# A change to a kernel

A Trainium2 kernel in raw Bass. Each change is traced through the code before it is run; then its result is given, and at the end why.

## The inputs

The reference program's inputs, by name, type and shape:

~~~text
L0_attn_x: float32 [2, 1024, 512]
L0_attn_wq: float32 [512, 512]
L0_attn_bq: float32 [512]
L0_attn_wk: float32 [512, 512]
L0_attn_bk: float32 [512]
L0_attn_wv: float32 [512, 512]
L0_attn_bv: float32 [512]
L0_attn_wo: float32 [512, 512]
L0_attn_bo: float32 [512]
L0_ffn_W_router: float32 [512, 8]
L0_ffn_W_gate: float32 [512, 1376]
L0_ffn_W_up: float32 [512, 1376]
L0_ffn_W_down: float32 [1376, 512]
L0_ffn_sA_gate: float32 [512, 8]
L0_ffn_sB_gate: float32 [8, 1376]
L0_ffn_sA_up: float32 [512, 8]
L0_ffn_sB_up: float32 [8, 1376]
L0_ffn_sA_down: float32 [1376, 8]
L0_ffn_sB_down: float32 [8, 512]
L0_ffn_A_gate: float32 [8, 512, 8]
L0_ffn_B_gate: float32 [8, 8, 1376]
L0_ffn_A_up: float32 [8, 512, 8]
L0_ffn_B_up: float32 [8, 8, 1376]
L0_ffn_A_down: float32 [8, 1376, 8]
L0_ffn_B_down: float32 [8, 8, 512]
L0_ffn_expert_bias: float32 [8]
~~~

## The kernel

This version passes the check below. Parts that the changes do not touch are left out, as marked.

~~~python
import math
from contextlib import ExitStack
import concourse.bass as bass
from concourse import mybir
ALU = mybir.AluOpType
ACT = mybir.ActivationFunctionType
F32 = mybir.dt.float32
F32R = mybir.dt.float32r
P = 128
BATCH, SEQ, D = 2, 1024, 512
TOK = BATCH * SEQ
KD = D // P
TILES = TOK // P
TB = SEQ // P
GT = 4
GN = GT * P
GROUPS = TOK // GN
GB = GROUPS // BATCH
HEADS, DK = 16, 32
E, R = 8, 8
TOP_K = 2
ER = E * R
DFF = 1376
FC = -(-DFF // P)
NZ = 2 * ER + 2 * R + E
AUG = P + 1
UPW = 2 * KD * P
UPB = 2 * 2 * P
UPC = UPW + UPB
DNR = ER + 2 * R
DNC = D + DNR
SH = ER
SL = ER + R
SH2 = 96
EPS_LN, EPS = 1e-5, 1e-8
RSCALE = 1.0 / R
STAGE2_LOADS = 8
WO_HALF = {TILES - 2: (0, 1), TILES - 1: (2, 3)}
ROUTE_STEPS = 10
INPUTS = {
    "x": (TOK, D), "wkT": (P, KD, D), "wvT": (P, KD, D), "wqT": (P, KD, D), "woT": (P, KD, D),
    "bk": (1, D), "bv": (1, D), "bo": (1, D), "bq": (P, KD), "a_all": (P, KD, NZ), "ebias": (1, E),
    "ffn_up": (P, FC, UPC), "ffn_dn": (P, FC, DNC), "b_dn": (P, 2, D),
    "ident": (P, P), "headmask": (P, P), "headcol": (P, KD, HEADS), "headrow": (P, KD, P), "earlier": (1, E, E),
}
def program(nc, dram, out, scr_x, scr_z, scr_att):
    ctx = ExitStack()
    with ctx:
        def sem(name):
            return ctx.enter_context(nc.semaphore(name))
        def sb(name, shape, dt=F32):
            return ctx.enter_context(nc.sbuf_tensor(name, shape, dt))
        ident = sb("ident_sb", [P, P])
        wtok = sb("wtok", [P, TILES, E])
        bdn = sb("bdn", [P, 2, D], F32R)
        dn_raw = sb("dn_raw", [P, FC, DNC])
        kvacc = sb("kvacc", [P, BATCH, KD, AUG])
        bo_b = sb("bo_b", [P, D])
        bq_c = sb("bq_c", [P, KD])
        nbq = sb("nbq", [P, KD])
        place = [-(-nc.sbuf_base // 32) * 32]
        def at(name, shape, dt=F32):
            size = 4 * math.prod(shape[1:])
            t = nc.alloc_sbuf_tensor_at(name, shape, dt, offset=place[0])
            place[0] += -(-size // 32) * 32
            assert place[0] <= nc.sbuf_usable_end, (name, place[0])
            return t
# ... lines 68 to 70 left out
        LATE = -(-2 * KD * D // UPC)
# ... lines 72 to 85 left out
        ksel = at("ksel", [P, BATCH, KD, HEADS])
# ... lines 87 to 90 left out
        qn_l = at("qn_l", [P, KD, GN], F32R)
        end_at = place[0]
        kcur = at("kcur", [P, KD, HEADS])
        rr = at("rr", [P, GN], F32R)
        x3r = at("x3r", [P, GT, D])
        place[0] = m_l_at
        w_raw = at("w_raw", [P, 2, KD, D])
        raw_end = place[0]
        place[0] = end_at
        hmask = at("hmask", [P, P])
        hcol = at("hcol", [P, KD, HEADS])
        hrow_raw = at("hrow_raw", [P, KD, P])
        bdn_raw = at("bdn_raw", [P, 2, D])
        bv_b = at("bv_b", [P, D])
        place[0] = base
        wk_h = at("wk_h", [P, KD, D], F32R)
        wk_l = at("wk_l", [P, KD, D], F32R)
        wv_h = at("wv_h", [P, KD, D], F32R)
        wv_l = at("wv_l", [P, KD, D], F32R)
        a_h = at("a_h", [P, KD, NZ], F32R)
        a_l = at("a_l", [P, KD, NZ], F32R)
        a_raw = at("a_raw", [P, KD, NZ])
        xt = at("xt", [P, 2, 2, KD, P], F32R)
        xt_h, xt_l = xt[:, :, 0], xt[:, :, 1]
        bk_b = at("bk_b", [P, D])
        xn = at("xn", [P, D])
        assert place[0] <= m_l_at
        place[0] = raw_end
        kexp = at("kexp", [P, D])
        assert place[0] <= qf_at
        place[0] = qf_at
        kf = at("kf", [P, 2, D])
        vf = at("vf", [P, 2, KD, AUG])
        stage2_at = place[0]
        kvm = at("kvm", [P, BATCH, KD, P])
        kvt_h = at("kvt_h", [P, KD, P], F32R)
        kvt_l = at("kvt_l", [P, KD, P], F32R)
        place[0] = stage2_at
        xin = at("xin", [P, 2, D])
        kb = at("kb", [P, D])
        krelu = at("krelu", [P, D])
        stats = at("stats", [P, 6])
        mv = at("mv", [P, 2])
        vare = at("vare", [P, 1])
        rstd = at("rstd", [P, 1])
# ... lines 136 to 139 left out
        earlier = at("earlier_sb", [P, E, E])
# ... lines 141 to 172 left out
        wexp = at("wexp", [P, GN])
        zw = at("zw", [P, GN])
        zd1 = at("zd1", [P, GN], F32R)
        zd2 = at("zd2", [P, GN], F32R)
        bank = [ctx.enter_context(nc.psum_tensor(f"bank{i}", [P, 512], F32)) for i in range(2)]
        pair = ctx.enter_context(nc.psum_tensor("bank23", [P, 2, 512], F32))
        bank += [pair[:, 0, :], pair[:, 1, :]]
        bank += [ctx.enter_context(nc.psum_tensor(f"bank{i}", [P, 512], F32)) for i in range(4, 8)]
        ps_kvt, ps_m = bank[7], [[bank[4], bank[5]] * 2, [bank[3], bank[7], bank[6], bank[1]]]
        ps_xt, ps_k, ps_kv, ps_v, ps_z, ps_zt = bank[0], bank[1], pair, bank[4], bank[5], bank[6]
        ps_q, ps_den, ps_exp, ps_att = [bank[0], bank[1]], bank[2], [bank[4], bank[5]], [bank[6], bank[7]]
        ps_out, ps_zd, ps_g, ps_u, ps_t = bank[0:4], bank[4], bank[5], bank[6], bank[7]
        consts_in = sem("consts_in")
        ident_in = sem("ident_in")
        wk_in = sem("wk_in")
        wv_in = sem("wv_in")
        a_in = sem("a_in")
        bn_done = sem("bn_done")
        rr_clear = sem("rr_clear")
# ... lines 192 to 204 left out
        kexp_done = sem("kexp_done")
        kf_done = sem("kf_done")
        v_ready = sem("v_ready")
        vf_done = sem("vf_done")
# ... lines 209 to 215 left out
        kvacc_done = sem("kvacc_done")
# ... lines 217 to 229 left out
        s2_in = sem("s2_in")
# ... lines 231 to 234 left out
        kvm_done = sem("kvm_done")
# ... lines 236 to 291 left out
        kvb_done = sem("kvb_done")
        bdn_done = sem("bdn_done")
        out_done = sem("out_done")
        def wait(eng, s, value):
            if not isinstance(value, int) or value > 0:
                eng.wait_ge(s, value)
        def tiles(eng, body):
            body(0, 0, 0)
            body(1, 0, 1)
            with eng.Fori(0, TILES // 2 - 2) as p:
                body(2 * p + 2, p + 1, 0)
                body(2 * p + 3, p + 1, 1)
            for t in range(TILES - 2, TILES):
                body(t, t // 2, t % 2)
        def behind(t, n):
            return not isinstance(t, int) or t >= n
        def ahead(t, n):
            return not isinstance(t, int) or t + n < TILES
        block = ctx.enter_context(nc.Block())
        @block.sync
        def _(sp):
            def load_x(t, s):
                sp.dma_start(xin[:, s, :], dram["x"][bass.ds(t * P, P), :]).then_inc(xin_in[s], 16)
            load_x(0, 0)
            sp.dma_start(ident[:], dram["ident"]).then_inc(ident_in, 16)
            sp.dma_start(w_raw[:, 0], dram["wkT"]).then_inc(wk_in, 16)
            load_x(1, 1)
            sp.dma_start(w_raw[:, 1], dram["wvT"]).then_inc(wv_in, 16)
            sp.dma_start(a_raw[:], dram["a_all"]).then_inc(a_in, 16)
            sp.wait_ge(ln_done, 1)
            load_x(2, 0)
            def x3_load(g):
                sp.dma_start(x3[:].rearrange("p t i k n -> p t (i k n)").bitcast(F32), scr_x[:, bass.ds(g * GT, GT)]
                             ).then_inc(x3_in, 16)
            def store_z(t):
                sp.wait_ge(zt_done, t + 1)
                sp.dma_start(scr_z[:, bass.ds(t, 1)], zt[:].rearrange("p (o k) n -> p o (k n)", o=1).bitcast(F32)
                             ).then_inc(scr_zd, 16)
            def stage1(t, s, more=True):
                if more:
                    sp.wait_ge(ln_done, t + 2)
                    load_x(t + 3, 1 - s)
                sp.wait_ge(xtl_done, t + 1)
                sp.dma_start(scr_x[:, bass.ds(t, 1)], xt[:, s:s + 1].rearrange("p o i k n -> p o (i k n)").bitcast(F32)
                             ).then_inc(scr_xd[s], 16)
            stage1(0, 0)
            for dst, name in ((hmask, "headmask"), (hcol, "headcol"), (hrow_raw, "headrow"), (bdn_raw, "b_dn")):
                sp.dma_start(dst[:], dram[name]).then_inc(s2_in, 16)
            for dst, name in ((bv_b, "bv"), (bo_b, "bo")):
                sp.dma_start(dst[:], dram[name].to_broadcast([P, D])).then_inc(s2_in, 16)
            sp.wait_ge(wsetl_done, 2 * KD)
            sp.dma_start(w_raw[:, 0], dram["woT"]).then_inc(s2_in, 16)
            sp.dma_start(w_raw[:, 1], dram["wqT"]).then_inc(s2_in, 16)
            def load_ffn(c):
                sp.dma_start(up_raw[:, bass.ds(c, 1)], dram["ffn_up"][:, bass.ds(c, 1)]).then_inc(up_in, 16)
                sp.dma_start(dn_raw[:, bass.ds(c, 1)], dram["ffn_dn"][:, bass.ds(c, 1)]).then_inc(dn_in, 16)
            stage1(1, 1)
            with sp.Fori(0, TILES // 2 - 3) as p:
                stage1(2 * p + 2, 0)
# ... lines 351 to 365 left out
            def x4_load(g):
                sp.dma_start(x4[:, bass.ds(g % 2, 1)].rearrange("p o t i k n -> p (o t) (i k n)").bitcast(F32),
                             scr_x[:, bass.ds(g * GT, GT)]).then_inc(x4_in, 16)
            def z4_load(g):
                sp.dma_start(z4[:].rearrange("p t k n -> p t (k n)").bitcast(F32), scr_z[:, bass.ds(g * GT, GT)]
                             ).then_inc(z4_in, 16)
            def x3r_load(t, s):
                sp.dma_start(x3r[:, s, :], dram["x"][bass.ds(t * P, P), :]).then_inc(x3r_in[s], 16)
            def att_store(g, more):
                for j in range(GT):
                    t = g * GT + j
                    sp.wait_ge(att_done, t + 1)
                    sp.dma_start(scr_att[bass.ds(t * P, P), :], x3r[:, j, :]).then_inc(att_out, 16)
                if more:
                    sp.wait_ge(att_out, 16 * GT * (g + 1))
                    for j in range(GT):
                        x3r_load((g + 1) * GT + j, j)
# ... lines 383 to 401 left out
            def res_load(g):
                sp.dma_start(res[:], scr_att[bass.ds(g * GN, GN), :].rearrange("(j p) n -> p j n", p=P)).then_inc(res_in, 16)
            def store(g):
                for j in range(GT):
                    sp.wait_ge(o_done, g * GT + j + 1)
                    sp.dma_start(out[bass.ds((g * GT + j) * P, P), :], res[:, j, :]).then_inc(out_done, 16)
            res_load(0)
            with sp.Fori(0, GROUPS - 1) as g:
# ... lines 410 to 416 left out
                res_load(g + 1)
            store(GROUPS - 1)
            sp.wait_ge(out_done, 16 * TILES)
        @block.gpsimd
        def _(pool):
            for c, value in ((epsln, EPS_LN), (one, 1.0), (minus, -1.0), (eps, EPS), (lora_rank, float(R))):
                nc.gpsimd.memset(c[:], value)
            nc.gpsimd.memset(kvacc[:], 0.0)
            nc.gpsimd.memset(zst[:].bitcast(F32), 0.0)
            nc.gpsimd.memset(vf[:, :, :, P:AUG], 1.0)
            nc.gpsimd.memset(mhalf[:], -0.5).then_inc(vare_done, 1)
            pool.wait_ge(vare_done, 1)
            def rstd_of(t):
                pool.wait_ge(ln_stats, t + 1)
                nc.gpsimd.tensor_tensor(vare[:], mv[:, 1:2], epsln[:], ALU.add).then_inc(vare_done, 1)
                pool.wait_ge(vare_done, t + 2)
                nc.gpsimd.tensor_tensor(rstd[:], vare[:], mhalf[:], ALU.pow).then_inc(ln_rstd, 1)
            tt = nc.gpsimd.tensor_tensor
            def links(t):
                done = 0
                def link(ins):
                    nonlocal done
                    done += 1
                    ins.then_inc(route_step, 1)
                    pool.wait_ge(route_step, t * ROUTE_STEPS + done)
                return link
            def route(t):
                link = links(t)
                pool.wait_ge(rexp_done, t + 1)
                tt(rden1[:], rexp[:], one[:].to_broadcast([P, E]), ALU.add).then_inc(rden1_done, 1)
                pool.wait_ge(ahead_done, t + 1)
                link(tt(eq[:], eq[:], earlier[:], ALU.mult))
                link(tt(gt[:], gt[:], eq[:], ALU.add))
                for h in (4, 2):
                    link(tt(gt[:, :, 0:h], gt[:, :, 0:h], gt[:, :, h:2 * h], ALU.add))
                tt(rank[:], gt[:, :, 0], gt[:, :, 1], ALU.add).then_inc(rank_done, 1)
                pool.wait_ge(sel_done, t + 1)
                link(tt(ssum[:, 0:4], sel[:, 0:4], sel[:, 4:8], ALU.add))
# ... lines 455 to 459 left out
                tt(wtok[:, bass.ds(t, 1), :].rearrange("p o e -> p (o e)"), sel[:], ssum[:, 0:1].to_broadcast([P, E]),
                   ALU.mult).then_inc(route_done, 1)
            rstd_of(0)
            for dst, name in ((bk_b, "bk"), (eb_b, "ebias")):
# ... lines 464 to 473 left out
            def key_sums(g):
                wait(pool, den_ready, g)
                nc.gpsimd.tensor_copy(kcur[:], ksel[:, bass.ds(g // GB, 1)].rearrange("p o k n -> p (o k) n")
                                      ).then_inc(kcur_done, 1)
            def residual(g):
                for j in range(GT):
                    pool.wait_ge(x3r_in[j], 16 * (g + 1))
                    nc.gpsimd.tensor_tensor(x3r[:, j, :], x3r[:, j, :], bo_b[:], ALU.add).then_inc(xbo_done, 1)
            pool.wait_ge(bdn_done, 1)
            pool.wait_ge(ksel_done, BATCH)
            def normalised_lo(g):
                for c in range(KD):
                    pool.wait_ge(qnh_done, g * KD + c + 1)
                    tt(qn_l[:, c, :], qf[:, c, :], qn_h[:, c, :].bitcast(F32), ALU.subtract).then_inc(qnl_done, 1)
# ... lines 488 to 496 left out
        def _(act):
            def round_to(dst, src):
                return nc.scalar.activation(dst, src, ACT.Copy)
            def shared_cols(st):
                return st[:, :, 1, SH:].rearrange("p a (b c) -> p a b c", c=32)[:, :, :, 0:R]
            def tokens_hi(t, s, uses):
                act.wait_ge(xt_ready, t + 1)
                wait(act, scr_xd[s], 16 * uses)
                round_to(xt_h[:, s].rearrange("p k n -> p (k n)"), ps_xt[:]).then_inc(xth_done, 1)
            def lora_hi(t):
                act.wait_ge(zf_done, t + 1)
                round_to(zst[:, :, :, 0:ER], zf[:].unsqueeze(2).to_broadcast([P, 2, 2, ER]))
                round_to(shared_cols(zst), zs[:].unsqueeze(2).to_broadcast([P, 2, 2, R])).then_inc(zhi_done, 1)
            def lora_out(t):
                act.wait_ge(zt_ready, t + 1)
                act.wait_ge(scr_zd, 16 * (t + 1))
                round_to(zt[:].rearrange("p k n -> p (k n)"), ps_zt[:]).then_inc(zt_done, 1)
            def stage1(t, half, s):
                first = isinstance(t, int) and t == 0
                if first:
                    tokens_hi(1, 1, 0)
                if isinstance(t, int) and t in WO_HALF:
                    act.wait_ge(s2_in, 16 * STAGE2_LOADS)
                    for k in WO_HALF[t]:
                        round_to(wo_h[:, k], w_raw[:, 0, k]).then_inc(woh_done, 1)
                act.wait_ge(kb_done, t + 1)
                nc.scalar.activation(krelu[:], kb[:], ACT.Relu, scale=-1.0).then_inc(krelu_done, 1)
                act.wait_ge(krelu_done, t + 1)
                wait(act, kf_done, t)
                nc.scalar.activation(kexp[:], krelu[:], ACT.Exp, scale=-1.0).then_inc(kexp_done, 1)
                if ahead(t, 1) and not first:
                    tokens_hi(t + 1, 1 - s, half + s)
                if behind(t, 2):
                    lora_out(t - 2)
                act.wait_ge(v_ready, t + 1)
                round_to(vf[:, s, :, 0:P], ps_v[:].rearrange("p (k n) -> p k n", n=P)).then_inc(vf_done, 1)
                if behind(t, 1):
                    lora_hi(t - 1)
                act.wait_ge(zraw_done, t + 1)
                nc.scalar.activation(rexp[:], zraw[:, NZ - E:], ACT.Exp, scale=-1.0).then_inc(rexp_done, 1)
            act.sem_inc(scr_zd, 16)
            act.wait_ge(wk_in, 16)
            for k in range(KD):
                round_to(wk_h[:, k], w_raw[:, 0, k]).then_inc(wseth_done, 1)
                if k == 0:
                    tokens_hi(0, 0, 0)
            act.wait_ge(wv_in, 16)
            for k in range(KD):
                round_to(wv_h[:, k], w_raw[:, 1, k]).then_inc(wseth_done, 1)
            act.wait_ge(a_in, 16)
            round_to(a_h[:], a_raw[:]).then_inc(wseth_done, 1)
            tiles(act, stage1)
            def kvt_hi(b):
                act.wait_ge(kvt_ready, b + 1)
                wait(act, m_ready, b * KD)
                round_to(kvt_h[:].rearrange("p k n -> p (k n)"), ps_kvt[:]).then_inc(kvt_h_done, 1)
            def m_hi(b, cs):
                for c in cs:
                    act.wait_ge(m_ready, b * KD + c + 1)
                    round_to(m_h[:, b, c], ps_m[b][c][:]).then_inc(m_h_done, 1)
            kvt_hi(0)
            act.wait_ge(z_ready, TILES)
            for s in range(2):
                act.wait_ge(scr_xd[s], 16 * TILES // 2)
            for k in range(KD):
                round_to(wq_h[:, k], w_raw[:, 1, k]).then_inc(wqh_done, 1)
            lora_out(TILES - 2)
            def queries(g, cs=range(KD)):
                for c in cs:
                    n = g * KD + c
                    act.wait_ge(q_ready, n + 1)
                    wait(act, q_done, n - 1)
                    nc.scalar.activation(qexp[:, c % 2, :], ps_q[c % 2][:], ACT.Relu, scale=-1.0,
                                         bias=nbq[:, c:c + 1]).then_inc(qrelu_done, 1)
                    act.wait_ge(qrelu_done, n + 1)
                    nc.scalar.activation(qexp[:, c % 2, :], qexp[:, c % 2, :], ACT.Exp, scale=-1.0).then_inc(qexp_done, 1)
            def normalised(g, more=True):
                act.wait_ge(rden_done, g + 1)
                round_to(rr[0:HEADS, :], den[0:HEADS, :]).then_inc(rrh_done, 1)
                wait(act, att_ready, g * GT)
                for c in range(KD):
                    if c == 2 and more:
                        queries(g + 1, (0,))
                    act.wait_ge(qn_done, g * KD + c + 1)
                    round_to(qn_h[:, c, :], qf[:, c, :]).then_inc(qnh_done, 1)
            def split_up(c, s, through):
                act.wait_ge(u_ready, through + 1)
                round_to(up_h[:, s, :], up_raw[:, bass.ds(c, 1), :].rearrange("p o n -> p (o n)")).then_inc(uph_done, 1)
# ... lines 585 to 609 left out
            def split_dn(c, s, through):
                act.wait_ge(d_done, through + 1)
                round_to(dn_h[:, s, :], dn_raw[:, bass.ds(c, 1), :].rearrange("p o n -> p (o n)")).then_inc(dnh_done, 1)
# ... lines 613 to 630 left out
            def lora_down_hi(g):
                act.wait_ge(zw_done, g + 1)
                round_to(zd1[0:ER, :], zw[0:ER, :])
                round_to(zd2[0:DNR, :], zw[0:DNR, :]).then_inc(zdh_done, 1)
            def weights_out(g):
                act.wait_ge(wexp_ready, g + 1)
                round_to(wexp[:], ps_t[:]).then_inc(wexp_done, 1)
            def group(g, before=None):
                n = g * FC
                chunk(n, 0, 0, first=True, before=before)
                chunk(n + 1, 1, 1)
                weights_out(g)
                with act.Fori(0, (FC - 3) // 2) as i:
                    chunk(n + 2 * i + 2, 2 * i + 2, 0)
                    chunk(n + 2 * i + 3, 2 * i + 3, 1)
                chunk(n + FC - 1, FC - 1, 0, last=True)
            act.wait_ge(dn_in, 16 * FC)
            act.sem_inc(hidh_done, 1)
            act.wait_ge(qnl_done, GROUPS * KD)
            nc.scalar.activation(silu[:, 0:1], ident[:, 0:1], ACT.Silu).then_inc(silu_done, 1)
            act.wait_ge(silu_done, 1)
            group(0)
# ... lines 653 to 656 left out
        def _(dve):
            def sub(dst, a, b):
                return nc.vector.tensor_tensor(dst, a, b.bitcast(F32), ALU.subtract)
            def stats_of(t, s, uses):
                dve.wait_ge(xin_in[s], 16 * (uses + 1))
                nc.vector.bn_stats(stats[:], xin[:, s, :]).then_inc(bn_done, 1)
                dve.wait_ge(bn_done, t + 1)
                wait(dve, ln_done, t)
                nc.vector.memset(spare[:], 0.0)
                nc.vector.bn_aggr(mv[:], stats[:]).then_inc(ln_stats, 1)
            def normalise(t, s):
                dve.wait_ge(ln_rstd, t + 1)
                wait(dve, xt_ready, t)
                nc.vector.tensor_scalar(xn[:], xin[:, s, :], mv[:, 0:1], rstd[:], ALU.subtract, ALU.mult
                                        ).then_inc(ln_done, 1)
            def tokens_lo(t, s):
                dve.wait_ge(xth_done, t + 1)
                sub(xt_l[:, s].rearrange("p k n -> p (k n)"), ps_xt[:], xt_h[:, s].rearrange("p k n -> p (k n)")
                    ).then_inc(xtl_done, 1)
            def key_values(t, pair):
                dve.wait_ge(kv_ready, t + 1)
                acc = kvacc[:, bass.ds(pair // (TB // 2), 1)].rearrange("p o (a b) n -> p (o a) (b n)", b=2)
                nc.vector.tensor_tensor(acc, acc, ps_kv[:, :, 0:2 * AUG], ALU.add).then_inc(kvacc_done, 1)
                dve.wait_ge(kvacc_done, pair + 2)
            def stack_lo(st, zf_, zs_):
                sub(st[:, :, 0, ER:2 * ER], zf_[:], st[:, :, 0, 0:ER])
                return sub(st[:, :, 1, SL:SL + R], zs_[:], st[:, :, 1, SH:SH + R])
            def compare(t):
                dve.wait_ge(rden1_done, t + 1)
                nc.vector.reciprocal(score[:], rden1[:]).then_inc(score_done, 1)
                dve.wait_ge(score_done, 2 * t + 1)
                nc.vector.tensor_tensor(biased[:], score[:], eb_b[:], ALU.add).then_inc(score_done, 1)
                dve.wait_ge(score_done, 2 * t + 2)
                other = biased[:].unsqueeze(1).to_broadcast([P, E, E])
                own = biased[:].unsqueeze(2).to_broadcast([P, E, E])
                nc.vector.tensor_tensor(gt[:], other, own, ALU.is_gt)
                nc.vector.tensor_tensor(eq[:], other, own, ALU.is_equal).then_inc(ahead_done, 1)
            def select(t):
                dve.wait_ge(rank_done, t + 1)
                nc.vector.scalar_tensor_tensor(sel[:], rank[:], float(TOP_K), score[:], ALU.is_lt, ALU.mult
                                               ).then_inc(sel_done, 1)
            def lora_weighted(t):
                dve.wait_ge(route_done, t + 1)
                nc.vector.tensor_scalar(zs[:], zraw[:, 2 * ER:2 * ER + 2 * R].rearrange("p (a r) -> p a r", a=2),
                                        RSCALE, None, ALU.mult)
                weight = wtok[:, bass.ds(t, 1), :].unsqueeze(3).to_broadcast([P, 1, E, R])
                for a in range(2):
                    last = nc.vector.tensor_tensor(
                        zf[:, a:a + 1].rearrange("p a (e r) -> p a e r", e=E),
                        zraw[:, a * ER:(a + 1) * ER].rearrange("p (a e r) -> p a e r", a=1, e=E), weight, ALU.mult)
                last.then_inc(zf_done, 1)
            def lora_lo(t):
                dve.wait_ge(zf_done, t + 1)
                dve.wait_ge(zhi_done, t + 1)
                stack_lo(zst, zf, zs).then_inc(zst_done, 1)
            def stage1(t, half, s):
                first = isinstance(t, int) and t == 0
                if not first:
                    compare(t - 1)
                    select(t - 1)
                dve.wait_ge(k_ready, t + 1)
                nc.vector.tensor_tensor(kb[:], ps_k[:], bk_b[:], ALU.add).then_inc(kb_done, 1)
                if first:
                    tokens_lo(1, 1)
                if ahead(t, 2):
                    stats_of(t + 2, s, half + 1)
                else:
                    for k in WO_HALF[t]:
                        dve.wait_ge(woh_done, k + 1)
                        sub(wo_l[:, k], w_raw[:, 0, k], wo_h[:, k]).then_inc(wol_done, 1)
                dve.wait_ge(kexp_done, t + 1)
                nc.vector.scalar_tensor_tensor(kf[:, s, :], kb[:], 0.0, kexp[:], ALU.max, ALU.add).then_inc(kf_done, 1)
                if ahead(t, 1) and not first:
                    tokens_lo(t + 1, 1 - s)
                if isinstance(t, int) and t == TILES - 2:
                    heads_of(0)
                if not first:
                    lora_weighted(t - 1)
                if ahead(t, 2):
                    normalise(t + 2, s)
                if not first:
                    lora_lo(t - 1)
                dve.wait_ge(z_ready, t + 1)
                nc.vector.tensor_copy(zraw[:], ps_z[:, 0:NZ]).then_inc(zraw_done, 1)
                if s == 0 and not first:
                    key_values(t - 1, half - 1)
# ... lines 743 to 752 left out
                sub(wv_l[:, k], w_raw[:, 1, k], wv_h[:, k]).then_inc(wsetl_done, 1)
                if k == 1:
                    normalise(1, 1)
            dve.wait_ge(wseth_done, 2 * KD + 1)
            sub(a_l[:], a_raw[:], a_h[:]).then_inc(wsetl_done, 1)
            dve.sem_inc(kvacc_done, 1)
            dve.wait_ge(consts_in, 64)
            def heads_of(b):
                for c in range(KD):
                    nc.vector.scalar_tensor_tensor(kvm[:, b, c, :], bv_b[:, c * P:(c + 1) * P], kvacc[:, b, c, P:AUG],
                                                   kvacc[:, b, c, 0:P], ALU.mult, ALU.add).then_inc(kvb_done, 1)
                dve.wait_ge(kvb_done, (b + 1) * KD)
                nc.vector.tensor_tensor(kvm[:, b], kvm[:, b], hmask[:].unsqueeze(1).to_broadcast([P, KD, P]),
                                        ALU.mult).then_inc(kvm_done, 1)
            nc.vector.tensor_scalar(nbq[:], bq_c[:], -1.0, None, ALU.mult).then_inc(nbq_done, 1)
            tiles(dve, stage1)
            def kvt_lo(b):
                dve.wait_ge(kvt_h_done, b + 1)
                sub(kvt_l[:].rearrange("p k n -> p (k n)"), ps_kvt[:], kvt_h[:].rearrange("p k n -> p (k n)")
                    ).then_inc(kvt_l_done, 1)
            def m_lo(b, cs):
                for c in cs:
                    dve.wait_ge(m_h_done, b * KD + c + 1)
                    sub(m_l[:, b, c], ps_m[b][c][:], m_h[:, b, c]).then_inc(m_l_done, 1)
            def queries(g, cs=range(KD)):
                for c in cs:
                    n = g * KD + c
                    dve.wait_ge(qrelu_done, n + 1)
                    wait(dve, qnl_done, n - KD + 1)
                    nc.vector.tensor_scalar(qf[:, c, :], ps_q[c % 2][:], bq_c[:, c:c + 1], 0.0, ALU.add, ALU.max
                                            ).then_inc(qmax_done, 1)
                    dve.wait_ge(qmax_done, n + 1)
                    dve.wait_ge(qexp_done, n + 1)
                    nc.vector.tensor_tensor(qf[:, c, :], qf[:, c, :], qexp[:, c % 2, :], ALU.add).then_inc(q_done, 1)
            def attention(g, js, banks=ps_att):
                for j in js:
                    t = g * GT + j
                    dve.wait_ge(att_ready, t + 1)
                    dve.wait_ge(xbo_done, t + 1)
                    nc.vector.tensor_tensor(x3r[:, j, :], x3r[:, j, :], banks[j % 2][:], ALU.add
                                            ).then_inc(att_done, 1)
            def group(g, first=False, then=None):
# ... lines 795 to 799 left out
                dve.wait_ge(den_ready, g + 1)
                nc.vector.tensor_scalar(den[0:HEADS, :], ps_den[0:HEADS, :], EPS, None, ALU.add).then_inc(dene_done, 1)
                dve.wait_ge(dene_done, g + 1)
                nc.vector.reciprocal(den[0:HEADS, :], den[0:HEADS, :]).then_inc(rden_done, 1)
                dve.wait_ge(rden_done, g + 1)
                dve.wait_ge(rrh_done, g + 1)
                sub(rr[DK:DK + HEADS, :], den[0:HEADS, :], rr[0:HEADS, :]).then_inc(rr_done, 1)
                if first:
                    dve.wait_ge(scr_zd, 16 * (TILES + 1))
                else:
                    attention(g - 1, (2, 3))
                def scaled(c):
                    dve.wait_ge(exp_ready, g * KD + c + 1)
                    nc.vector.tensor_tensor(qf[:, c, :], qf[:, c, :], ps_exp[c % 2][:], ALU.mult).then_inc(qn_done, 1)
                for c in range(KD):
                    if c == 2 and first:
# ... lines 816 to 824 left out
            m_lo(0, (0, 1))
            heads_of(1)
            queries(0, (0,))
            m_lo(0, (2, 3))
            compare(TILES - 1)
            select(TILES - 1)
            kvt_lo(1)
            queries(0, (1,))
            for b in range(BATCH):
                nc.vector.tensor_tensor(ksel[:, b], hcol[:], kvacc[:, b, :, P:AUG].to_broadcast([P, KD, HEADS]), ALU.mult
                                        ).then_inc(ksel_done, 1)
            lora_weighted(TILES - 1)
            lora_lo(TILES - 1)
            dve.wait_ge(bdnh_done, 1)
            sub(bdn[0:SH2, 1], bdn_raw[0:SH2, 1], bdn[0:SH2, 1]).then_inc(bdnl_done, 1)
            queries(0, (2, 3))
            dve.wait_ge(bdn_done, 1)
            nc.vector.memset(rr[:].bitcast(F32), 0.0).then_inc(rr_clear, 1)
            dve.wait_ge(rr_clear, 1)
# ... lines 844 to 847 left out
            def split_up(c, s, nth):
                raw = up_raw[:, bass.ds(c, 1), :].rearrange("p o n -> p (o n)")
                dve.wait_ge(uph_done, nth)
                sub(up_l[:, s, :], raw[:, 0:UPW], up_h[:, s, 0:UPW])
                for r0, r1 in ((0, ER), (SH2, P)):
                    rows = up_h[r0:r1, s, UPW:].rearrange("p (a b n) -> p a b n", a=2, b=2)[:, :, 1]
                    last = sub(rows, raw[r0:r1, UPW:].rearrange("p (a b n) -> p a b n", a=2, b=2)[:, :, 1], rows)
                last.then_inc(upl_done, 1)
            def split_dn(c, s, nth):
                dve.wait_ge(dnh_done, nth)
                sub(dn_l[:, s, :], dn_raw[:, bass.ds(c, 1), :].rearrange("p o n -> p (o n)"), dn_h[:, s, :]
                    ).then_inc(dnl_done, 1)
            def chunk(n, c, s, last=False, due=None):
# ... lines 861 to 868 left out
                dve.wait_ge(hidl_done, n + 1)
                nc.vector.tensor_tensor(hf[:], ps_u[:], silu[:], ALU.mult).then_inc(h_done, 1)
                dve.wait_ge(h_done, n + 2)
                dve.wait_ge(hidh_done, n + 2)
# ... lines 873 to 875 left out
            def weights_of(g):
                nc.vector.tensor_copy(wcur[:, :, 0:ER].rearrange("p j (e r) -> p j e r", e=E),
                                      wtok[:, bass.ds(g * GT, GT), :].unsqueeze(3).to_broadcast([P, GT, E, R])
                                      ).then_inc(wcur_done, 1)
            def lora_down_weighted(g):
                dve.wait_ge(zd_ready, g + 1)
                dve.wait_ge(wexp_done, g + 1)
                nc.vector.tensor_tensor(zw[0:DNR, :], ps_zd[0:DNR, :], wexp[0:DNR, :], ALU.mult).then_inc(zw_done, 1)
            def lora_down_lo(g):
                dve.wait_ge(zdh_done, g + 1)
                sub(zd1[ER:2 * ER, :], zw[0:ER, :], zd1[0:ER, :])
                sub(zd2[SH2:SH2 + R, :], zw[SH:SH + R, :], zd2[SH:SH + R, :]).then_inc(zdl_done, 1)
            def results(g):
                dve.wait_ge(res_in, 16 * (g + 1))
                for j in range(GT):
                    dve.wait_ge(o_ready, g * GT + j + 1)
                    nc.vector.tensor_tensor(res[:, j, :], res[:, j, :], ps_out[j][:], ALU.add).then_inc(o_done, 1)
# ... lines 893 to 921 left out
        def _(pe):
            def product(dst, lhs, rhs, start, stop, **kw):
                (lh, ll), (rh, rl) = lhs, rhs
                nc.tensor.matmul(dst, lh, rh, start=start, stop=False, **kw)
                nc.tensor.matmul(dst, lh, rl, start=False, stop=False, **kw)
                return nc.tensor.matmul(dst, ll, rh, start=False, stop=stop, **kw)
            def tile_of(dst, s, wh, wl, split_before=None):
                for k in range(KD):
                    if split_before is not None:
                        pe.wait_ge(wsetl_done, split_before + k + 1)
                    last = product(dst, (xt_h[:, s, k, :], xt_l[:, s, k, :]), (wh[:, k, :], wl[:, k, :]),
                                   k == 0, k == KD - 1)
                return last
            def transpose_tokens(t):
                pe.wait_ge(ln_done, t + 1)
                wait(pe, xtl_done, t)
                for k in range(KD):
                    last = nc.tensor.transpose(ps_xt[:, k * P:(k + 1) * P], xn[:, k * P:(k + 1) * P], ident[:])
                last.then_inc(xt_ready, 1)
            def keys_by_values(t, pair, s):
                pe.wait_ge(kf_done, t + 1)
                pe.wait_ge(vf_done, t + 1)
                if s == 0:
                    pe.wait_ge(kvacc_done, pair + 1)
                for c in range(KD):
                    last = nc.tensor.matmul(ps_kv[:, c // 2, (c % 2) * AUG:(c % 2 + 1) * AUG],
                                            kf[:, s, c * P:(c + 1) * P], vf[:, s, c, :],
                                            start=(s == 0 and c % 2 == 0), stop=(s == 1), skip_group_check=True)
                last.then_inc(kv_ready, 1)
            def lora_transposed(t):
                pe.wait_ge(zst_done, t + 1)
                for k in range(4):
                    last = nc.tensor.transpose(ps_zt[:, k * P:(k + 1) * P], zst[:, k // 2, k % 2, :].bitcast(F32), ident[:])
                last.then_inc(zt_ready, 1)
            def stage1(t, half, s):
                first = isinstance(t, int) and t == 0
                pe.wait_ge(xtl_done, t + 1)
                wait(pe, kb_done, t)
                tile_of(ps_k[:], s, wk_h, wk_l, split_before=0 if first else None).then_inc(k_ready, 1)
                if ahead(t, 1) and not first:
                    transpose_tokens(t + 1)
                if behind(t, 2):
                    lora_transposed(t - 2)
                wait(pe, vf_done, t)
                tile_of(ps_v[:], s, wv_h, wv_l, split_before=KD if first else None).then_inc(v_ready, 1)
                if first:
                    transpose_tokens(1)
                wait(pe, zraw_done, t)
                if first:
                    pe.wait_ge(wsetl_done, 2 * KD + 1)
                tile_of(ps_z[:, 0:NZ], s, a_h, a_l).then_inc(z_ready, 1)
                if not first:
                    keys_by_values(t - 1, half - 1 + s, 1 - s)
            pe.sem_inc(u_ready, 1)
            pe.sem_inc(d_done, 1)
            def keep_busy(dst, n):
                for _ in range(n):
                    nc.tensor.matmul(dst[:, 0:P], ident[:], ident[:], start=True, stop=True)
# ... lines 980 to 984 left out
            def kv_transposed(b):
                pe.wait_ge(kvm_done, b + 1)
                wait(pe, kvt_l_done, b)
                for c in range(KD):
                    last = nc.tensor.transpose(ps_kvt[:, c * P:(c + 1) * P], kvm[:, b, c, :], ident[:])
                last.then_inc(kvt_ready, 1)
            def m_of(b, cs):
                pe.wait_ge(kvt_l_done, b + 1)
                pe.wait_ge(wol_done, KD)
                for c in cs:
                    if b == 0:
                        wait(pe, m_l_done, c - 1)
                    product(ps_m[b][c][:], (kvt_h[:, c, :], kvt_l[:, c, :]), (wo_h[:, c, :], wo_l[:, c, :]),
                            True, True).then_inc(m_ready, 1)
# ... lines 999 to 1001 left out
            def queries(g, cs=range(KD), first=False):
                if 0 in cs:
                    pe.wait_ge(x3_in, 16 * (g + 1))
                for c in cs:
                    wait(pe, qmax_done, g * KD + c - 1)
                    for k in range(KD):
                        if first:
                            pe.wait_ge(wql_done, k + 1)
                        cols = slice(c * P, (c + 1) * P)
                        rhs = (x3[:, :, 0, k, :], x3[:, :, 1, k, :])
                        last = product(ps_q[c % 2][:], (wq_h[:, k, cols], wq_l[:, k, cols]), rhs,
                                       k == 0, k == KD - 1)
                    last.then_inc(q_ready, 1)
            def denominators(g):
                pe.wait_ge(kcur_done, g + 1)
                pe.wait_ge(q_done, (g + 1) * KD)
                wait(pe, rden_done, g)
                for c in range(KD):
                    last = nc.tensor.matmul(ps_den[0:HEADS, :], kcur[:, c, :], qf[:, c, :], start=(c == 0), stop=(c == KD - 1))
                last.then_inc(den_ready, 1)
            def expand(g, cs):
                pe.wait_ge(rr_done, g + 1)
                for c in cs:
                    wait(pe, qn_done, g * KD + c - 1)
                    nc.tensor.matmul(ps_exp[c % 2][:], hrow[:, c, :], rr[:], start=True, stop=True).then_inc(exp_ready, 1)
            def attention(g, js, banks=ps_att):
                pe.wait_ge(qnl_done, (g + 1) * KD)
                for j in js:
                    t = g * GT + j
                    if j >= 2:
                        pe.wait_ge(att_done, t - 1)
                    for c in range(KD):
                        rhs = [m[:, bass.ds(g // GB, 1), c, :].rearrange("p o n -> p (o n)") for m in (m_h, m_l)]
                        cols = slice(j * P, (j + 1) * P)
                        last = product(banks[j % 2][:], (qn_h[:, c, cols], qn_l[:, c, cols]), rhs, c == 0, c == KD - 1)
                    last.then_inc(att_ready, 1)
# ... lines 1038 to 1056 left out
            def group3(g, more=True):
                queries(g, (1, 2, 3))
                attention(g - 1, (0, 1))
                denominators(g)
                attention(g - 1, (2, 3))
                expand(g, (0, 1))
                if more:
                    queries(g + 1, (0,))
                    expand(g, (2, 3))
# ... lines 1066 to 1086 left out
            def gate_up(g, n, s):
                gate_or_up(g, n, s, 0)
                gate_or_up(g, n, s, 1)
            def down(g, n, s, first=False, last=False):
                def lora_down(first, last):
                    for i, (h, w) in enumerate(((hid_h, dn_h), (hid_h, dn_l), (hid_l, dn_h))):
                        d = nc.tensor.matmul(ps_zd[0:DNR, :], w[:, s, D:], h[:, s, :], start=(first and i == 0),
                                             stop=(last and i == 2), skip_group_check=True)
                    return d
# ... lines 1096 to 1109 left out
            def weights_transposed(g):
                pe.wait_ge(wcur_done, g + 1)
                for j in range(GT):
                    last = nc.tensor.transpose(ps_t[:, j * P:(j + 1) * P], wcur[:, j, :], ident[:])
                last.then_inc(wexp_ready, 1)
            def lora_add(g):
                pe.wait_ge(zdl_done, g + 1)
                for j in range(GT):
                    cols = slice(j * P, (j + 1) * P)
                    nc.tensor.matmul(ps_out[j][:], zd1[:, cols], bdn[:, 0, :], start=False, stop=False,
                                     skip_group_check=True)
                    nc.tensor.matmul(ps_out[j][:], zd2[:, cols], bdn[:, 1, :], start=False, stop=True,
                                     skip_group_check=True).then_inc(o_ready, 1)
# ... lines 1123 to 1152 left out
def kernel(**inputs):
# ... lines 1154 to 1158 left out
    attn = {k.split("_", 2)[2]: np.asarray(v) for k, v in inputs.items() if k.startswith("L0_attn_")}
    def chunked(w):
        return np.ascontiguousarray(w.reshape(-1, P, w.shape[1]).transpose(1, 0, 2))
    def padded(w, rows, cols):
        full = np.zeros((rows, cols), f32)
        full[:w.shape[0], :w.shape[1]] = w
        return full
    def experts_in(a):
        return a.transpose(1, 0, 2).reshape(a.shape[1], ER)
    def experts_out(b):
        return b.reshape(ER, b.shape[2])
    def blocks(b, shared):
        full = np.zeros((P, 2, b.shape[1]), f32)
        full[0:ER, 0] = full[ER:2 * ER, 0] = full[0:ER, 1] = b
        full[SH:SH + R, 1] = full[SL:SL + R, 1] = full[SH2:SH2 + R, 1] = shared
        return full
# ... lines 1175 to 1183 left out
    a_all = np.concatenate([experts_in(given["A_gate"]), experts_in(given["A_up"]), given["sA_gate"],
                            given["sA_up"], given["W_router"]], axis=1)
    head = np.arange(D) // DK
    headcol = np.zeros((P, KD, HEADS), f32)
    headrow = np.zeros((P, KD, P), f32)
    for c in range(D):
        headcol[c % P, c // P, head[c]] = 1.0
        headrow[head[c], c // P, c % P] = headrow[DK + head[c], c // P, c % P] = 1.0
    arrays = {
        "x": attn["x"].reshape(TOK, D),
        "wkT": chunked(attn["wk"].T), "wvT": chunked(attn["wv"].T),
        "wqT": chunked(attn["wq"].T), "woT": chunked(attn["wo"].T),
        "bk": attn["bk"].reshape(1, D), "bv": attn["bv"].reshape(1, D), "bo": attn["bo"].reshape(1, D),
        "bq": attn["bq"].reshape(KD, P).T,
        "a_all": chunked(a_all), "ebias": given["expert_bias"].reshape(1, E),
        "ffn_up": ffn_up, "ffn_dn": chunked(padded(ffn_dn, wide, DNC)),
        "b_dn": blocks(experts_out(given["B_down"]), given["sB_down"]),
        "ident": np.eye(P, dtype=f32), "headmask": np.kron(np.eye(P // DK, dtype=f32), np.ones((DK, DK), f32)),
        "headcol": headcol, "headrow": headrow,
        "earlier": np.tril(np.ones((E, E), f32), -1).reshape(1, E, E),
    }
    nc = bacc.Bacc("TRN2", target_bir_lowering=False, num_devices=1)
    dram, feeds = {}, {}
    for name, shape in INPUTS.items():
        feeds[f"in_{name}"] = np.ascontiguousarray(arrays[name])
        assert feeds[f"in_{name}"].shape == shape
        dram[name] = nc.dram_tensor(f"in_{name}", shape, F32, kind="ExternalInput").ap()
    out = nc.dram_tensor("out_0", (TOK, D), F32, kind="ExternalOutput").ap()
    scr_x = nc.dram_tensor("scr_x", (P, TILES, 2 * KD * P), F32, kind="Internal").ap()
    scr_z = nc.dram_tensor("scr_z", (P, TILES, 4 * P), F32, kind="Internal").ap()
    scr_att = nc.dram_tensor("scr_att", (TOK, D), F32, kind="Internal").ap()
# ... lines 1215 to 1218 left out
~~~

## The check

Each version is built for the chip and then run in the instruction-level simulator with its race detector on. The run must end, and the outputs must be finite and agree with the reference within bounds. A version can fail by a data race, a semaphore race, a deadlock, NaN or inf, wrong values, a read of memory that it has not written, or a refusal by the build. The simulator fills memory that was never written with NaN and refuses most reads of bytes that still belong to an earlier tile. The race detector takes semaphore waits and drains, with what follows from them, as order. Queue order serves between TensorE's matmuls and transposes, except in the row-tile case below; on another engine it does not order a compute instruction's write after an earlier compute instruction's read, whatever the distance. It also counts as data races, when nothing orders them, two engines on one PSUM bank and 32-partition quadrant, reads included; two matmuls from different row tiles of one tiling mode into one bank and quadrant; and two Pool instructions in which different Q7 cores both read or both write the same 16 partitions, the cores being counted from each operand's start partition. A wait on an engine's compute instruction covers its earlier compute instructions. Most reads of SBUF or PSUM bytes last written under another tensor's name are refused, padding included.

## Change 1, to the kernel above

~~~diff
--- before.py
+++ after.py
@@ -17,13 +17,14 @@
 GROUPS = TOK // GN
 GB = GROUPS // BATCH
 HEADS, DK = 16, 32
+HC = P // DK
 E, R = 8, 8
 TOP_K = 2
 ER = E * R
 DFF = 1376
 FC = -(-DFF // P)
 NZ = 2 * ER + 2 * R + E
-AUG = P + 1
+AUG = DK + 1
 UPW = 2 * KD * P
 UPB = 2 * 2 * P
 UPC = UPW + UPB
@@ -39,9 +40,9 @@
 ROUTE_STEPS = 10
 INPUTS = {
     "x": (TOK, D), "wkT": (P, KD, D), "wvT": (P, KD, D), "wqT": (P, KD, D), "woT": (P, KD, D),
-    "bk": (1, D), "bv": (1, D), "bo": (1, D), "bq": (P, KD), "a_all": (P, KD, NZ), "ebias": (1, E),
+    "bk": (1, D), "bv": (P, KD, DK), "bo": (1, D), "bq": (P, KD), "a_all": (P, KD, NZ), "ebias": (1, E),
     "ffn_up": (P, FC, UPC), "ffn_dn": (P, FC, DNC), "b_dn": (P, 2, D),
-    "ident": (P, P), "headmask": (P, P), "headcol": (P, KD, HEADS), "headrow": (P, KD, P), "earlier": (1, E, E),
+    "ident": (P, P), "headmask": (P, HC), "headcol": (P, KD, HEADS), "headrow": (P, KD, P), "earlier": (1, E, E),
 }
 def program(nc, dram, out, scr_x, scr_z, scr_att):
     ctx = ExitStack()
@@ -55,6 +56,7 @@
         bdn = sb("bdn", [P, 2, D], F32R)
         dn_raw = sb("dn_raw", [P, FC, DNC])
         kvacc = sb("kvacc", [P, BATCH, KD, AUG])
+        kvb = sb("kvb", [P, KD, DK])
         bo_b = sb("bo_b", [P, D])
         bq_c = sb("bq_c", [P, KD])
         nbq = sb("nbq", [P, KD])
@@ -97,11 +99,11 @@
         w_raw = at("w_raw", [P, 2, KD, D])
         raw_end = place[0]
         place[0] = end_at
-        hmask = at("hmask", [P, P])
+        hmask = at("hmask", [P, HC])
         hcol = at("hcol", [P, KD, HEADS])
         hrow_raw = at("hrow_raw", [P, KD, P])
         bdn_raw = at("bdn_raw", [P, 2, D])
-        bv_b = at("bv_b", [P, D])
+        bv_b = at("bv_b", [P, KD, DK])
         place[0] = base
         wk_h = at("wk_h", [P, KD, D], F32R)
         wk_l = at("wk_l", [P, KD, D], F32R)
@@ -120,7 +122,7 @@
         assert place[0] <= qf_at
         place[0] = qf_at
         kf = at("kf", [P, 2, D])
-        vf = at("vf", [P, 2, KD, AUG])
+        vf = at("vf", [P, 2, KD, HC, AUG])
         stage2_at = place[0]
         kvm = at("kvm", [P, BATCH, KD, P])
         kvt_h = at("kvt_h", [P, KD, P], F32R)
@@ -179,7 +181,7 @@
         bank += [pair[:, 0, :], pair[:, 1, :]]
         bank += [ctx.enter_context(nc.psum_tensor(f"bank{i}", [P, 512], F32)) for i in range(4, 8)]
         ps_kvt, ps_m = bank[7], [[bank[4], bank[5]] * 2, [bank[3], bank[7], bank[6], bank[1]]]
-        ps_xt, ps_k, ps_kv, ps_v, ps_z, ps_zt = bank[0], bank[1], pair, bank[4], bank[5], bank[6]
+        ps_xt, ps_k, ps_kv, ps_v, ps_z, ps_zt = bank[0], bank[1], bank[2], bank[4], bank[5], bank[6]
         ps_q, ps_den, ps_exp, ps_att = [bank[0], bank[1]], bank[2], [bank[4], bank[5]], [bank[6], bank[7]]
         ps_out, ps_zd, ps_g, ps_u, ps_t = bank[0:4], bank[4], bank[5], bank[6], bank[7]
         consts_in = sem("consts_in")
@@ -337,8 +339,8 @@
             stage1(0, 0)
             for dst, name in ((hmask, "headmask"), (hcol, "headcol"), (hrow_raw, "headrow"), (bdn_raw, "b_dn")):
                 sp.dma_start(dst[:], dram[name]).then_inc(s2_in, 16)
-            for dst, name in ((bv_b, "bv"), (bo_b, "bo")):
-                sp.dma_start(dst[:], dram[name].to_broadcast([P, D])).then_inc(s2_in, 16)
+            sp.dma_start(bv_b[:], dram["bv"]).then_inc(s2_in, 16)
+            sp.dma_start(bo_b[:], dram["bo"].to_broadcast([P, D])).then_inc(s2_in, 16)
             sp.wait_ge(wsetl_done, 2 * KD)
             sp.dma_start(w_raw[:, 0], dram["woT"]).then_inc(s2_in, 16)
             sp.dma_start(w_raw[:, 1], dram["wqT"]).then_inc(s2_in, 16)
@@ -423,7 +425,7 @@
                 nc.gpsimd.memset(c[:], value)
             nc.gpsimd.memset(kvacc[:], 0.0)
             nc.gpsimd.memset(zst[:].bitcast(F32), 0.0)
-            nc.gpsimd.memset(vf[:, :, :, P:AUG], 1.0)
+            nc.gpsimd.memset(vf[:, :, :, :, DK:AUG], 1.0)
             nc.gpsimd.memset(mhalf[:], -0.5).then_inc(vare_done, 1)
             pool.wait_ge(vare_done, 1)
             def rstd_of(t):
@@ -529,7 +531,7 @@
                 if behind(t, 2):
                     lora_out(t - 2)
                 act.wait_ge(v_ready, t + 1)
-                round_to(vf[:, s, :, 0:P], ps_v[:].rearrange("p (k n) -> p k n", n=P)).then_inc(vf_done, 1)
+                round_to(vf[:, s, :, :, 0:DK], ps_v[:].rearrange("p (k h n) -> p k h n", k=KD, h=HC)).then_inc(vf_done, 1)
                 if behind(t, 1):
                     lora_hi(t - 1)
                 act.wait_ge(zraw_done, t + 1)
@@ -675,8 +677,8 @@
                     ).then_inc(xtl_done, 1)
             def key_values(t, pair):
                 dve.wait_ge(kv_ready, t + 1)
-                acc = kvacc[:, bass.ds(pair // (TB // 2), 1)].rearrange("p o (a b) n -> p (o a) (b n)", b=2)
-                nc.vector.tensor_tensor(acc, acc, ps_kv[:, :, 0:2 * AUG], ALU.add).then_inc(kvacc_done, 1)
+                acc = kvacc[:, bass.ds(pair // (TB // 2), 1)].rearrange("p o k n -> p (o k n)")
+                nc.vector.tensor_tensor(acc, acc, ps_kv[:, 0:KD * AUG], ALU.add).then_inc(kvacc_done, 1)
                 dve.wait_ge(kvacc_done, pair + 2)
             def stack_lo(st, zf_, zs_):
                 sub(st[:, :, 0, ER:2 * ER], zf_[:], st[:, :, 0, 0:ER])
@@ -759,11 +761,12 @@
             dve.wait_ge(consts_in, 64)
             def heads_of(b):
                 for c in range(KD):
-                    nc.vector.scalar_tensor_tensor(kvm[:, b, c, :], bv_b[:, c * P:(c + 1) * P], kvacc[:, b, c, P:AUG],
-                                                   kvacc[:, b, c, 0:P], ALU.mult, ALU.add).then_inc(kvb_done, 1)
+                    nc.vector.scalar_tensor_tensor(kvb[:, c, :], bv_b[:, c, :], kvacc[:, b, c, DK:AUG],
+                                                   kvacc[:, b, c, 0:DK], ALU.mult, ALU.add).then_inc(kvb_done, 1)
                 dve.wait_ge(kvb_done, (b + 1) * KD)
-                nc.vector.tensor_tensor(kvm[:, b], kvm[:, b], hmask[:].unsqueeze(1).to_broadcast([P, KD, P]),
-                                        ALU.mult).then_inc(kvm_done, 1)
+                nc.vector.tensor_tensor(kvm[:, b].rearrange("p k (h n) -> p k h n", n=DK),
+                                        kvb[:].unsqueeze(2).to_broadcast([P, KD, HC, DK]),
+                                        hmask[:].unsqueeze(1).unsqueeze(3).to_broadcast([P, KD, HC, DK]), ALU.mult).then_inc(kvm_done, 1)
             nc.vector.tensor_scalar(nbq[:], bq_c[:], -1.0, None, ALU.mult).then_inc(nbq_done, 1)
             tiles(dve, stage1)
             def kvt_lo(b):
@@ -831,7 +834,7 @@
             kvt_lo(1)
             queries(0, (1,))
             for b in range(BATCH):
-                nc.vector.tensor_tensor(ksel[:, b], hcol[:], kvacc[:, b, :, P:AUG].to_broadcast([P, KD, HEADS]), ALU.mult
+                nc.vector.tensor_tensor(ksel[:, b], hcol[:], kvacc[:, b, :, DK:AUG].to_broadcast([P, KD, HEADS]), ALU.mult
                                         ).then_inc(ksel_done, 1)
             lora_weighted(TILES - 1)
             lora_lo(TILES - 1)
@@ -944,9 +947,11 @@
                 if s == 0:
                     pe.wait_ge(kvacc_done, pair + 1)
                 for c in range(KD):
-                    last = nc.tensor.matmul(ps_kv[:, c // 2, (c % 2) * AUG:(c % 2 + 1) * AUG],
-                                            kf[:, s, c * P:(c + 1) * P], vf[:, s, c, :],
-                                            start=(s == 0 and c % 2 == 0), stop=(s == 1), skip_group_check=True)
+                    for h in range(HC):
+                        col = c * P + h * DK
+                        last = nc.tensor.matmul(ps_kv[h * DK:(h + 1) * DK, c * AUG:(c + 1) * AUG],
+                                                kf[:, s, col:col + DK], vf[:, s, c, h, :],
+                                                start=(s == 0 and c == 0), stop=(s == 1), skip_group_check=True)
                 last.then_inc(kv_ready, 1)
             def lora_transposed(t):
                 pe.wait_ge(zst_done, t + 1)
@@ -1193,12 +1198,12 @@
         "x": attn["x"].reshape(TOK, D),
         "wkT": chunked(attn["wk"].T), "wvT": chunked(attn["wv"].T),
         "wqT": chunked(attn["wq"].T), "woT": chunked(attn["wo"].T),
-        "bk": attn["bk"].reshape(1, D), "bv": attn["bv"].reshape(1, D), "bo": attn["bo"].reshape(1, D),
+        "bk": attn["bk"].reshape(1, D), "bv": np.repeat(attn["bv"].reshape(KD, HC, 1, DK), DK, axis=2).reshape(KD, P, DK).transpose(1, 0, 2), "bo": attn["bo"].reshape(1, D),
         "bq": attn["bq"].reshape(KD, P).T,
         "a_all": chunked(a_all), "ebias": given["expert_bias"].reshape(1, E),
         "ffn_up": ffn_up, "ffn_dn": chunked(padded(ffn_dn, wide, DNC)),
         "b_dn": blocks(experts_out(given["B_down"]), given["sB_down"]),
-        "ident": np.eye(P, dtype=f32), "headmask": np.kron(np.eye(P // DK, dtype=f32), np.ones((DK, DK), f32)),
+        "ident": np.eye(P, dtype=f32), "headmask": np.repeat(np.eye(HC, dtype=f32), DK, axis=0),
         "headcol": headcol, "headrow": headrow,
         "earlier": np.tril(np.ones((E, E), f32), -1).reshape(1, E, E),
     }
~~~

### Trace

1. Hunks in diff order.
 - Constants: `HC` = 4 is new and `AUG` goes from 129 to 33.
 - `INPUTS`: `bv` becomes (128, 4, 32) and `headmask` becomes (128, 4).
 - `kvb` [128, 4, 32] is new SBUF. `hmask` and `bv_b` shrink, and `vf` becomes [128, 2, 4, 4, 33].
 - `ps_kv` becomes bank 2 alone.
 - SP: `bv` is loaded without a broadcast, still adding to `s2_in`.
 - Pool: the ones memset goes to column 32 of each head.
 - ACT: `round_to(vf[:, s, :, :, 0:DK], ...)`.
 - DVE: `key_values`, `heads_of` and the `ksel` slice.
 - PE: sixteen 32-column matmuls replace four.
 - Host: the `bv` and `headmask` arrays.

2. Host arrays. `attn["bv"].reshape(KD, HC, 1, DK)` repeated 32 times on axis 2 gives (4, 4, 32, 32). This reshapes to (4, 128, 32) and transposes to (128, 4, 32), so the shape assertion holds. Row h*32+i, chunk c, column n holds bv of head (c, h), element n. `np.repeat(np.eye(HC), DK, axis=0)` is (128, 4), with row h*32+i equal to unit vector h.

3. Space. `kvacc` falls from 2*4*129*4 = 4128 bytes to 1056, while `kvb` adds 512, so the base drops. `vf` grows from 4128 to 4224 bytes, which moves `stage2_at` up 96. `hmask` and `bv_b` fall by 496 and 1536 bytes. `kf` and `vf` together now cover 8320 bytes from `qf_at` against 8224; `qf` is 8192 bytes if it begins there. The tail was already 32 bytes past that length and is now 128. The tensor following `qf` is in left-out lines, so its name cannot be stated. Query-stage writers such as `qexp` and `qf` run after `q_ready`, a PE increment whose wait covers earlier PE instructions.

4. `kvm` and `xin` both still start at `stage2_at`: `kvm[:, 0]` covers `xin` slot 0, and `kvm[:, 1]` covers slot 1, 2048 bytes each. The last slot 0 read is `normalise(14, 0)`, issued in trip 12. `heads_of(0)` is issued in trip 14, and DVE has by then passed `kexp_done` ≥ 15. That exponential follows PE and DVE work on tile 14, which starts from `ln_done` ≥ 15, the increment of that very normalise. Could a byte of `kvm` remain under the name `xin`? The new multiply writes all 4*4*32 = 512 columns, zeros included, so none does.

5. PE operands. For c=0, h=3 the output is `ps_kv[96:128, 0:33]`, the stationary operand is `kf[:, s, 96:128]` (128 rows, 32 columns) and the moving operand is `vf[:, s, 0, 3, :]` (33 columns). Is partition 96 a legal output start? The Trainium skill's TensorE page lets column tiles take starts 0, 32, 64 and 96, with the output's start partition fixing the tile. Columns end at 4*33 = 132 of 512, inside one bank. The contraction is over all 128 rows, so row tiles do not differ and the row-tile collision does not arise.

6. Accumulation bits. Four heads open groups in one bank, all with start at c=0. Does head 1's start wipe head 0's partial sum? The Trainium skill's PSUM page makes the cleared region the bank times the written quadrants, and each head owns exactly one quadrant. Within quadrant h at s=0, c=0 clears the bits and writes columns 0:33. Then c=1, 2, 3 write 33:66, 66:99 and 99:132 without start, find clear bits and overwrite. At s=1 all bits of columns 0:132 are set and the products add. No start occurs after c=0, so no sum is lost.

7. Bank 2 between PE and DVE. DVE waits `kv_ready` ≥ t+1. The increment sits on c=3, h=3, and TensorE matmuls complete in program order, so all sixteen are covered. For pair 0, PE waits `kvacc_done` ≥ 1, given by `dve.sem_inc(kvacc_done, 1)`. For pair 3 it waits 4, which needs three adds besides that increment; for pair 7 it waits 8. Each wait precedes the first s=0 matmul and follows the preceding bank read. The increment totals are unchanged. Bank 3 is simply idle in stage 1; `ps_m` and `ps_den` take banks 3 and 2 later.

8. `key_values`: `acc` flattens to [128, 132] and `ps_kv[:, 0:KD * AUG]` is [128, 132], one PSUM input with the other in SBUF, which is legal. Partition h*32+i, chunk c holds feature c*128+h*32+i against its own head's 32 values plus the token sum. `ksel` reads column 32, so each feature's key sum lands on the same partition as before.

9. `vf` writers. The ACT source `ps_v` splits as k=4, h=4, n=32, equal to the destination [128, 4, 4, 32]. Pool's memset fills column 32 of both slots. Its order before PE reads passes through the following `mhalf` memset on `vare_done`, then `rstd_of`, `ln_rstd` and `ln_done`. Pool's own wait `vare_done` ≥ 1 covers the earlier memsets, so every later Pool increment carries them. All 33 columns are written under `vf`.

10. `heads_of` operands. The multiply has three free dims, [4, 4, 32]: `kvb` with steps 32, 0, 1, `hmask` with steps 0, 1, 0, and a contiguous output. The skill names the two-tensor layout as three 3-D patterns, with the partition count carried separately, so it fits. The value is `kvb[p, c, n] * hmask[p, h']`, the required block diagonal. The read of `kvb` waits `kvb_done` ≥ (b+1)*4, covering its four writers. `bv_b` is present because DVE waited on `woh_done` in trip 14, and ACT had waited `s2_in` ≥ 128 before that, still eight loads of 16.

11. `kvb` has one buffer for both batches. Can `heads_of(1)` overwrite it while the batch 0 multiply still reads? Queue order on DVE would not settle this. In trip 14, after `heads_of(0)`, DVE runs `key_values(13, 6)`, whose last line waits `kvacc_done` ≥ 8 = 1 + 7, namely its own seventh add. That add comes later on DVE than the multiply, so the wait covers the read. In addition, `m_lo(0, (0, 1))` just before `heads_of(1)` waits `m_h_done`, which follows `m_ready`, `kvt_ready` and `kvm_done`. The write-after-read is doubly ordered.

12. Weighing up. The riskiest new access is the rewrite of `kvb`, closed by `dve.wait_ge(kvacc_done, pair + 2)`. Next come the quadrant-wise starts, closed by the per-quadrant zero region. A residual doubt is how the builder treats an output starting at partition 96 and the unseen tensor after `qf`; neither shows a fault in printed lines. The forecast is a pass.

Verdict before the run: it passes the check (chance of passing: 84 in 100).

### Result

The version passed the check. It also gave the right result on a Trainium2 chip.

## Why change 1 passed

A near version failed with a data race:

~~~text
RaceCondition: Single-core race (core 0)
WRITE(kvb_86) without proper synchronization with prior op READ(kb_90) which is DVE instruction #276, but this WRITE is only synchronized with DVE instructions through #273.
Prior Instruction I-1504 : DVE TensorScalarPtr wait:S[kexp_done]>=15 out=[dt.float32@kf_83_set:[[1024, 128], [1, 512]]] in=[dt.float32@kb_90_set:[[512, 128], [1, 512]], 0, dt.float32@kexp_82_set:[[512, 128], [1, 512]]] op0=AluOpType.max reverse0=False op1=AluOpType.add reverse1=False apply_transpose=False is_tensor_scalar_addr=False is_scalar_tensor_tensor=True is_tensor_tensor_scan=False negate_second_output=False  update:S[kf_done]++1
[cut]
~~~

From that version to this one:

~~~diff
--- before.py
+++ after.py
@@ -57,4 +57,5 @@
         dn_raw = sb("dn_raw", [P, FC, DNC])
         kvacc = sb("kvacc", [P, BATCH, KD, AUG])
+        kvb = sb("kvb", [P, KD, DK])
         bo_b = sb("bo_b", [P, D])
         bq_c = sb("bq_c", [P, KD])
@@ -125,5 +126,4 @@
         stage2_at = place[0]
         kvm = at("kvm", [P, BATCH, KD, P])
-        kvb = at("kvb", [P, KD, DK])
         kvt_h = at("kvt_h", [P, KD, P], F32R)
         kvt_l = at("kvt_l", [P, KD, P], F32R)
~~~

The easiest place to break was where `kvb` is put. Here `kvb = sb("kvb", [P, KD, DK])` gives it bytes of its own.

In the near version it followed `kvm` at `stage2_at`. `kvm` takes 2\*4\*128\*4 = 4096 bytes. `xin`, laid from the same `stage2_at`, takes 2\*512\*4 = 4096, and `kb` comes next. So the 512 bytes of `kvb` lay on the first 512 of `kb`.

The message names `WRITE(kvb_86)` against `READ(kb_90)`. That read is the `kf` instruction waiting `S[kexp_done]>=15`, which is trip 14. The writer's id is cut; it is likely the `scalar_tensor_tensor` of `heads_of(0)`, which follows in that trip. The write was ordered only through #273, the read was #276, and no printed wait between them follows from #276.

The deciding rule is the check's: outside TensorE, queue order does not order a compute instruction's write after an earlier compute instruction's read. In the kernel before the change `heads_of` wrote only `kvm`, over `xin`, so it did not touch `kb`.

The one buffer also serves both batches. `dve.wait_ge(kvacc_done, pair + 2)` in `key_values(13, 6)` waits for 8, DVE's own later add, so the batch 0 multiply has finished before `heads_of(1)`. Whether the near version would misbehave on a chip is not run.

The trace in hindsight. The forecast was right. Step 11 decided it for the reuse of `kvb` between batches, and steps 6 and 7 for bank 2.

The gap is one of coverage: step 1 calls `kvb` "new SBUF" and step 3 says it "adds 512", but none asks which bytes it shares or contrasts `sb` with `at`, the point on which the near version failed. Step 4 compared `kvm` with `xin` and stopped before `kb`.

The pass settles step 12's doubts for the check, on the output at partition 96 and the longer `vf` tail. The tensor after `qf` remains on left-out lines.

To carry over. When a change adds a scratch tensor to a kernel that overlays names at reused offsets, add up the bytes to see which older name lies under it. Then look for a wait that follows the last read of that name, even when reader and writer are on the same VectorE queue.
